# Attention output product moved from split float32r operands to one fp32 matmul, with the setup weight buffers re-placed in SBUF

A Trainium2 kernel in raw Bass, reviewed for correctness before it was run.

## The reference

~~~python
import numpy as np
import jax
import jax.numpy as jnp
def _softmax(x, axis=-1):
    return jax.nn.softmax(x, axis=axis)
def _gelu(x):
    return jax.nn.gelu(x, approximate=True)
def _silu(x):
    return jax.nn.silu(x)
def _sigmoid(x):
    return jax.nn.sigmoid(x)
def _layernorm(x, axis=-1, eps=1e-05):
    m = jnp.mean(x, axis=axis, keepdims=True)
    v = jnp.var(x, axis=axis, keepdims=True)
    return (x - m) / jnp.sqrt(v + eps)
def _scatter_add(tgt, idx, src, axis=0):
    return tgt.at[idx].add(src)
def _segment_sum(src, seg, n):
    return jax.ops.segment_sum(src, seg, n)
kernel_name = 'mk_cond_seq_d1_seqx_r2_5cddd0'
def setup_inputs(seed: int=0):
    np.random.seed(seed)
    _w = jnp.asarray
    def _rec_inputs():
        import jax
        import jax.numpy as jnp
        _rk = jax.random.key(seed)
        x = 7.22e-05 + 1 * jax.random.normal(jax.random.fold_in(_rk, 1), (64, 128, 512), jnp.float32)
        _lenS = 128 - jax.random.randint(jax.random.fold_in(_rk, 7), (64,), 0, max(1, 128 // 4) + 1, jnp.int32)
        _lenS2 = 128 - jax.random.randint(jax.random.fold_in(_rk, 8), (64,), 0, max(1, 128 // 4) + 1, jnp.int32)
        cond_1024 = 0.0061147 + 1.02565 * jax.random.normal(jax.random.fold_in(_rk, 11), (64, 512), jnp.float32)
        return (x, cond_1024)
    x, cond_1024 = _rec_inputs()
    def _L0_cond_setup():
        import jax, jax.numpy as jnp
        import numpy as np
        DIM = 512
        MLP_RATIO = 4
        EPS = 1e-06
        def rmsnorm(x, w):
            return x * jax.lax.rsqrt(jnp.mean(x * x, axis=-1, keepdims=True) + EPS) * w
        def film(x, cond, w, b):
            ss = cond @ w + b
            scale, shift = jnp.split(ss, 2, axis=-1)
            return x * (1.0 + scale[:, None, :]) + shift[:, None, :]
        key = jax.random.key(seed)
        ks = jax.random.split(key, 16)
        B, N, D = (4, 1024, DIM)
        H = D * MLP_RATIO
        s = lambda fan_in: 1.0 / np.sqrt(fan_in)
        return {'x': jax.random.normal(ks[0], (B, N, D), jnp.float32), 'cond': jax.random.normal(ks[1], (B, D), jnp.float32), 'norm1_w': jnp.ones((D,), jnp.float32), 'film1_w': jax.random.normal(ks[2], (D, 2 * D), jnp.float32) * s(D), 'film1_b': jnp.zeros((2 * D,), jnp.float32), 'q_w': jax.random.normal(ks[3], (D, D), jnp.float32) * s(D), 'q_b': jnp.zeros((D,), jnp.float32), 'k_w': jax.random.normal(ks[4], (D, D), jnp.float32) * s(D), 'k_b': jnp.zeros((D,), jnp.float32), 'v_w': jax.random.normal(ks[5], (D, D), jnp.float32) * s(D), 'v_b': jnp.zeros((D,), jnp.float32), 'proj_w': jax.random.normal(ks[6], (D, D), jnp.float32) * s(D), 'proj_b': jnp.zeros((D,), jnp.float32), 'norm2_w': jnp.ones((D,), jnp.float32), 'film2_w': jax.random.normal(ks[7], (D, 2 * D), jnp.float32) * s(D), 'film2_b': jnp.zeros((2 * D,), jnp.float32), 'mlp_w1': jax.random.normal(ks[8], (D, H), jnp.float32) * s(D), 'mlp_b1': jnp.zeros((H,), jnp.float32), 'mlp_w2': jax.random.normal(ks[9], (H, D), jnp.float32) * s(H), 'mlp_b2': jnp.zeros((D,), jnp.float32)}
    _L0_cond_all = _L0_cond_setup()
    _L0_cond_in = {k: v for k, v in _L0_cond_all.items() if k in ('norm1_w', 'film1_w', 'film1_b', 'q_w', 'q_b', 'k_w', 'k_b', 'v_w', 'v_b', 'proj_w', 'proj_b', 'norm2_w', 'film2_w', 'film2_b', 'mlp_w1', 'mlp_b1', 'mlp_w2', 'mlp_b2')}
    del _L0_cond_all
    return {'x': x, 'cond_1024': cond_1024, 'L0_cond_norm1_w': _L0_cond_in['norm1_w'], 'L0_cond_film1_w': _L0_cond_in['film1_w'], 'L0_cond_film1_b': _L0_cond_in['film1_b'], 'L0_cond_q_w': _L0_cond_in['q_w'], 'L0_cond_q_b': _L0_cond_in['q_b'], 'L0_cond_k_w': _L0_cond_in['k_w'], 'L0_cond_k_b': _L0_cond_in['k_b'], 'L0_cond_v_w': _L0_cond_in['v_w'], 'L0_cond_v_b': _L0_cond_in['v_b'], 'L0_cond_proj_w': _L0_cond_in['proj_w'], 'L0_cond_proj_b': _L0_cond_in['proj_b'], 'L0_cond_norm2_w': _L0_cond_in['norm2_w'], 'L0_cond_film2_w': _L0_cond_in['film2_w'], 'L0_cond_film2_b': _L0_cond_in['film2_b'], 'L0_cond_mlp_w1': _L0_cond_in['mlp_w1'], 'L0_cond_mlp_b1': _L0_cond_in['mlp_b1'], 'L0_cond_mlp_w2': _L0_cond_in['mlp_w2'], 'L0_cond_mlp_b2': _L0_cond_in['mlp_b2']}
def reference(x, cond_1024, L0_cond_norm1_w, L0_cond_film1_w, L0_cond_film1_b, L0_cond_q_w, L0_cond_q_b, L0_cond_k_w, L0_cond_k_b, L0_cond_v_w, L0_cond_v_b, L0_cond_proj_w, L0_cond_proj_b, L0_cond_norm2_w, L0_cond_film2_w, L0_cond_film2_b, L0_cond_mlp_w1, L0_cond_mlp_b1, L0_cond_mlp_w2, L0_cond_mlp_b2):
    import jax
    import jax.numpy as jnp
    def _L0_cond_ref(x, cond, norm1_w, film1_w, film1_b, q_w, q_b, k_w, k_b, v_w, v_b, proj_w, proj_b, norm2_w, film2_w, film2_b, mlp_w1, mlp_b1, mlp_w2, mlp_b2):
        import jax, jax.numpy as jnp
        import numpy as np
        DIM = 512
        MLP_RATIO = 4
        EPS = 1e-06
        def rmsnorm(x, w):
            return x * jax.lax.rsqrt(jnp.mean(x * x, axis=-1, keepdims=True) + EPS) * w
        def film(x, cond, w, b):
            ss = cond @ w + b
            scale, shift = jnp.split(ss, 2, axis=-1)
            return x * (1.0 + scale[:, None, :]) + shift[:, None, :]
        B, N, D = x.shape
        x_in = x
        h = film(rmsnorm(x, norm1_w), cond, film1_w, film1_b)
        Q = h @ q_w + q_b
        K = h @ k_w + k_b
        V = h @ v_w + v_b
        scores = jnp.einsum('bnd,bmd->bnm', Q, K) * D ** (-0.5)
        attn = jax.nn.softmax(scores, axis=-1)
        out = jnp.einsum('bnm,bmd->bnd', attn, V)
        x = x_in + (out @ proj_w + proj_b)
        x_in = x
        h = film(rmsnorm(x, norm2_w), cond, film2_w, film2_b)
        h = jax.nn.gelu(h @ mlp_w1 + mlp_b1, approximate=False) @ mlp_w2 + mlp_b2
        return x_in + h
    x = _L0_cond_ref(x, cond_1024, L0_cond_norm1_w, L0_cond_film1_w, L0_cond_film1_b, L0_cond_q_w, L0_cond_q_b, L0_cond_k_w, L0_cond_k_b, L0_cond_v_w, L0_cond_v_b, L0_cond_proj_w, L0_cond_proj_b, L0_cond_norm2_w, L0_cond_film2_w, L0_cond_film2_b, L0_cond_mlp_w1, L0_cond_mlp_b1, L0_cond_mlp_w2, L0_cond_mlp_b2)
    return x
_drawn_inputs = setup_inputs
def setup_inputs(seed=0):
    import zlib
    import numpy as np
    out = dict(_drawn_inputs(seed))
    spreads = {'L0_cond_norm1_w': (1.0, 0.2),
     'L0_cond_film1_b': (0.0, 0.1),
     'L0_cond_q_b': (0.0, 0.1),
     'L0_cond_k_b': (0.0, 0.1),
     'L0_cond_v_b': (0.0, 0.1),
     'L0_cond_proj_b': (0.0, 0.1),
     'L0_cond_norm2_w': (1.0, 0.2),
     'L0_cond_film2_b': (0.0, 0.1),
     'L0_cond_mlp_b1': (0.0, 0.1),
     'L0_cond_mlp_b2': (0.0, 0.1)}
    factors = {}
    for name, (base, spread) in spreads.items():
        noise = np.random.default_rng([zlib.crc32(name.encode()), seed]).standard_normal(out[name].shape)
        drawn = base * np.exp(spread * noise) if base else spread * noise
        out[name] = jnp.asarray(drawn.astype(out[name].dtype))
    for name, factor in factors.items():
        out[name] = (out[name] * factor).astype(out[name].dtype)
    return out
~~~

## The kernel before

This version passed the check below.

Parts that the change does not touch are left out, as marked.

~~~python
from contextlib import ExitStack
import concourse.bass as bass
from concourse import mybir
F32 = mybir.dt.float32
F32R = mybir.dt.float32r
ACT = mybir.ActivationFunctionType
ALU = mybir.AluOpType
AX_X = mybir.AxisListType.X
P = 128
EPS = 1e-6
GB = 4
TOK = GB * P
WARM_UP = 10
STAGE = 2
BLK = 32
def column_map(KD, KH):
    at, out = 0, {}
    for name, n in (("n1", KD), ("f1b", 2 * KD), ("bq", KD), ("bk", KD), ("bv", KD),
                    ("n2", KD), ("f2b", 2 * KD), ("b1", KH)):
        out[name] = (at, at + n)
        at += n
    return out
def split3(hi_a, lo_a, hi_b, lo_b):
    return ((hi_a, hi_b), (hi_a, lo_b), (lo_a, hi_b))
def wait_used(engine, sem, uses):
    if not isinstance(uses, int) or uses > 0:
        engine.wait_ge(sem, uses)
def group_pairs(engine, pairs, body):
    for p in range(2):
# ... lines 30 to 35 left out
def cond_block_kernel(nc, x, xT, cols, rows, condT, wqT, wkT, wq, wk, wvT, wp, f1w, f2w, w1, w2, out, x2):
    B, N, D = x.shape
    H = w1.shape[1]
    KD, KH = D // P, H // P
    GROUPS = B // GB
    PAIRS = GROUPS // 2
    SCALE = float(D) ** -0.5
    assert P // BLK == KD and N == P and KD == GB and D == TOK and KH % 4 == 0
    cmap = column_map(KD, KH)
    with ExitStack() as ctx:
        def tensor(stack, name, shape, dt=F32):
            return stack.enter_context(nc.sbuf_tensor(name, shape, dt))
        def sem(name):
            return ctx.enter_context(nc.semaphore(name))
        def sems(name, n):
            return [sem(f"{name}{i}") for i in range(n)]
        def keep(name, shape, dt=F32):
            return tensor(ctx, name, shape, dt)
        vecs = keep("vecs", [P, cols.shape[1]])
        ident = keep("ident", [P, P])
# ... lines 56 to 62 left out
        coef = keep("coef", [P, 2 * KD, GB])
        h_hi = [keep(f"h_hi{p}", [P, KD, TOK], F32R) for p in range(2)]
        h_lo = [keep(f"h_lo{p}", [P, KD, TOK], F32R) for p in range(2)]
        with ExitStack() as early:
            xT_in = tensor(early, "xT_in", [P, KD, TOK])
        with ExitStack() as early:
            x_norm = [tensor(early, f"x_norm{r}", [P, D]) for r in range(2)]
            h_mlp = [tensor(early, f"h_mlp{r}", [P, KD, P]) for r in range(2)]
        x_row = keep("x_row", [P, D])
        blocks = keep("blocks", [P, D // BLK, 2, BLK])
        h_half = keep("h_half", [P, P // BLK, KD, 2, BLK])
        stage = [keep(f"stage{r}", [P, D]) for r in range(STAGE)]
        with ExitStack() as early:
            wqT_sb, wkT_sb, wvT_sb, wp_sb = (tensor(early, n, [P, KD, D]) for n in ("wqT", "wkT", "wvT", "wp"))
            f1w_sb, f2w_sb = (tensor(early, n, [P, KD, 2 * D]) for n in ("f1w", "f2w"))
        with ExitStack() as early:
            wqT_lo, wkT_lo, wvT_lo, wp_lo = (tensor(early, n, [P, KD, D], F32R)
                                             for n in ("wqT_lo", "wkT_lo", "wvT_lo", "wp_lo"))
        w1_hi, w1_lo = keep("w1_hi", [P, KD, H], F32R), keep("w1_lo", [P, KD, H], F32R)
        with ExitStack() as attn:
            def own(name, shape, dt=F32):
                return tensor(attn, name, shape, dt)
            qk_hi, qk_lo, vp_hi, vp_lo = (own(n, [P, KD, D], F32R) for n in ("qk_hi", "qk_lo", "vp_hi", "vp_lo"))
            film1 = own("film1", [P, 2 * KD, B])
            attn_bias = own("attn_bias", [P, D])
            wk_bq, wq_bk, bq_bk_terms = (own(n, [P, KD]) for n in ("wk_bq", "wq_bk", "bq_bk_terms"))
            bq_bk = own("bq_bk", [P, 1])
            h = own("h", [P, KD, TOK])
            key_bias = own("key_bias", [P, TOK])
            v_hi, v_lo = own("v_hi", [P, GB, D], F32R), own("v_lo", [P, GB, D], F32R)
            probs = own("probs", [P, GB, P])
            top, exp_bias, den, rden = (own(n, [P, GB]) for n in ("top", "exp_bias", "den", "rden"))
            pT_hi, pT_lo = own("pT_hi", [P, TOK], F32R), own("pT_lo", [P, TOK], F32R)
            with ExitStack() as early:
                condT_sb = tensor(early, "condT", [P, KD, B])
                row_hi, row_lo = (tensor(early, n, [P, D], F32R) for n in ("row_hi", "row_lo"))
                bp_wide = tensor(early, "bp_wide", [P, D])
                one_plus = tensor(early, "one_plus", [P, 2, KD])
            g = own("g", [P, KD, TOK])
        w2_hi, w2_lo = keep("w2_hi", [P, KH, D], F32R), keep("w2_lo", [P, KH, D], F32R)
        act_full = [keep(f"act_full{r}", [P, TOK]) for r in range(2)]
        act_hi = [keep(f"act_hi{r}", [P, TOK], F32R) for r in range(2)]
        act_lo = [keep(f"act_lo{r}", [P, TOK], F32R) for r in range(2)]
        def bank(name, shape):
            return ctx.enter_context(nc.psum_tensor(name, shape, F32))
        ring = [bank(f"ring{r}", [P, D]) for r in range(4)]
        turn = [bank(f"turn{r}", [P, KD, P]) for r in range(2)]
        score = bank("score", [P, GB, P])
        pT = bank("pT", [P, TOK])
        vec = score[:].rearrange("p b t -> p (b t)")
        film_ps = pT[:].rearrange("p (j b) -> p j b", j=2 * KD)
        hidden = [vec, pT[:]]
        loads = ("vecs", "condT", "f1w_shift", "f2w", "bp", "b2", "bq_row", "bk_row")
        loaded = {n: sem("loaded_" + n) for n in loads}
        qk_loaded = sems("qk_loaded", KD)
        f1w_loaded = sems("f1w_loaded", KD)
        wq_loaded, wk_loaded = sem("wq_loaded"), sem("wk_loaded")
        ident_zero, ident_done, const_done, warmed = (
            sem(n) for n in ("ident_zero", "ident_done", "const_done", "warmed"))
        row_added, row_hi_done, row_lo_done = (sem(n) for n in ("row_added", "row_hi_done", "row_lo_done"))
        prod_full, prod_hi, prod_lo = (sems(n, KD) for n in ("prod_full", "prod_hi", "prod_lo"))
        vec_done, row_full, row_read = (sem(n) for n in ("vec_done", "row_full", "row_read"))
        film_full, film_read, one_plus_done, bq_bk_done = (
            sem(n) for n in ("film_full", "film_read", "one_plus_done", "bq_bk_done"))
        wv_loaded = sems("wv_loaded", KD)
        weights_hi, weights_lo = sem("weights_hi"), sem("weights_lo")
        ones_r_done = sem("ones_r_done")
        xT_loaded, rstd_hi_done, rstd_lo_done, diag_done, spread, x_scaled, h_done = (
            sem(n) for n in ("xT_loaded", "rstd_hi_done", "rstd_lo_done", "diag_done", "spread", "x_scaled", "h_done"))
        h_last_done = sem("h_last_done")
        x_loaded, stored = ([sems(f"{n}{p}_", GB) for p in range(2)] for n in ("x_loaded", "stored"))
        summed, eps_added, rstd_done, normed, biased = (
            sem(n) for n in ("summed", "eps_added", "rstd_done", "normed", "biased"))
        turn_full, modulated = sems("turn_full", 2), sems("modulated", 2)
        transposed, moved = sem("transposed"), sem("moved")
        coef_ready, h_hi_done, h_lo_done = sem("coef_ready"), sem("h_hi_done"), sem("h_lo_done")
        ring_full, ring_read = sems("ring_full", 4), sems("ring_read", 4)
        key_bias_done, v_hi_done, scored, top_done, bias_done, exp_done = (
            sem(n) for n in ("key_bias_done", "v_hi_done", "scored", "top_done", "bias_done", "exp_done"))
        pT_full, pT_hi_done, pT_read, rden_done = (sem(n) for n in ("pT_full", "pT_hi_done", "pT_read", "rden_done"))
        piece_loaded, piece_hi, pieces_split = sems("piece_loaded", STAGE), sem("piece_hi"), sem("pieces_split")
        hidden_full, hidden_read = sems("hidden_full", 2), sems("hidden_read", 2)
        act_hi_done, act_lo_done, act_used = sems("act_hi_done", 2), sems("act_lo_done", 2), sems("act_used", 2)
        total_full, total_read = sems("total_full", GB), sems("total_read", GB)
        xT_chunks = xT.rearrange("(k p) n -> p k n", p=P)
        x_groups, x2_groups, out_groups = (a.rearrange("(g b) t d -> g t b d", b=GB) for a in (x, x2, out))
        def col(name):
            a, b = cmap[name]
            return vecs[:, a:b]
        def tokens(b):
            return slice(b * P, (b + 1) * P)
        wqT_hi, wkT_hi, wvT_hi, wp_hi = h_hi[1], h_lo[1], v_hi, v_lo
        wq_sb, wk_sb, bk_row, bq_row = wqT_sb, wkT_sb, stage[0], stage[1]
        row_terms = key_bias
        diag_hi, diag_lo = pT_hi, pT_lo
        square = turn[1][:].rearrange("p k t -> p (k t)")
        def before_mlp(n):
            return isinstance(n, int) and n == GROUPS - 1
        def piece(w_1, w_2, t):
            if t < KH:
                return w_1[:, :, t * P:(t + 1) * P]
            return w_2[:, t - KH, :].rearrange("p (a n) -> p a n", a=KD)
        def pool_low(n):
            return () if w1_pieces(n) else range(KD // 2)
        def stage_of(t):
            return stage[t % STAGE][:].rearrange("p (a n) -> p a n", a=KD)
        W1_AT = {n: range(c * KH // 4, (c + 1) * KH // 4) for c, n in enumerate((0, 1, GROUPS - 2, GROUPS - 1))}
        def w1_pieces(n):
            return W1_AT.get(n, ()) if isinstance(n, int) else ()
        SUM_AT, NORM_AT, FILM_AT, SPLIT_AT = 3, (4, 9), (8, 13), (9, 14)
        MOVES = (P // BLK) ** 2
        def h_mlp_of(n, b):
            if isinstance(n, int) and n == 0:
                return h_mlp[b % 2][:].rearrange("p k (t s) -> p k t s", s=BLK)
            return h_half[:, :, :, b % 2, :].rearrange("p t k s -> p k t s")
        def h_part(part, b):
            return part[:, :, tokens(b)].rearrange("p k (t s) -> p k t s", s=BLK)
        block = ctx.enter_context(nc.Block())
        @block.sync
        def _(sp):
# ... lines 183 to 186 left out
            def load_xT(n):
                sp.dma_start(xT_in[:], xT_chunks[:, :, bass.ds(TOK * n, TOK)]).then_inc(xT_loaded, 16)
            def load_piece(t):
                if t >= STAGE:
# ... lines 191 to 197 left out
            for j in range(KD):
                sp.dma_start(f1w_sb[:, :, tokens(j)], chunked(f1w)[:, :, tokens(j)]).then_inc(f1w_loaded[j], 16)
            for k in range(KD):
                sp.dma_start(wqT_sb[:, k, :], wqT[tokens(k), :]).then_inc(qk_loaded[k], 16)
                sp.dma_start(wkT_sb[:, k, :], wkT[tokens(k), :]).then_inc(qk_loaded[k], 16)
            sp.dma_start(vecs[:], cols).then_inc(loaded["vecs"], 16)
            sp.dma_start(f1w_sb[:, :, D:2 * D], chunked(f1w)[:, :, D:2 * D]).then_inc(loaded["f1w_shift"], 16)
            for k in range(KD):
                sp.dma_start(wvT_sb[:, k, :], wvT[tokens(k), :]).then_inc(wv_loaded[k], 16)
                sp.dma_start(wp_sb[:, k, :], wp[tokens(k), :]).then_inc(wv_loaded[k], 16)
            for b in range(GB):
                load(0, x_groups, 0, b)
# ... lines 210 to 219 left out
            def attention(n, p, i):
# ... lines 221 to 228 left out
                for b in range(GB):
                    sp.wait_ge(ring_read[b], 3 * n + 3)
                    sp.dma_start(x2_groups[n][:, b, :], x_in[p][:, b, :]).then_inc(stored[p][b], 16)
                if isinstance(i, int) and n == GROUPS - 1:
# ... lines 233 to 272 left out
        def _(pool):
# ... lines 274 to 291 left out
            def diagonals(m):
# ... lines 293 to 296 left out
                nc.gpsimd.tensor_tensor(rstd_lo[:], rstd[:], rstd_hi[:].bitcast(F32),
                                        ALU.subtract).then_inc(rstd_lo_done, 1)
                for part, diag in ((rstd_hi, diag_hi), (rstd_lo, diag_lo)):
                    if part is rstd_lo:
# ... lines 301 to 308 left out
            def split_piece(t):
# ... lines 310 to 312 left out
                nc.gpsimd.tensor_tensor(piece(w1_lo, w2_lo, t), stage_of(t), piece(w1_hi, w2_hi, t).bitcast(F32),
                                        ALU.subtract).then_inc(pieces_split, 1)
            def h_low(m, p, k):
                pool.wait_ge(h_hi_done, KD * m + k + 1)
                nc.gpsimd.tensor_tensor(h_lo[p][:, k, :], h[:, k, :], h_hi[p][:, k, :].bitcast(F32),
                                        ALU.subtract).then_inc(h_lo_done, 1)
            def attention(n, p, i):
                norm(n + 1)
# ... lines 321 to 330 left out
            def mlp(n, p, i):
                late = []
                if isinstance(n, int) and n == 0:
                    for b in range(GB):
                        pool.wait_ge(ring_read[b], 3 * GROUPS)
                    for t in range(KH, KH + KH // 2):
                        split_piece(t)
# ... lines 338 to 354 left out
        def _(pe):
            def product(bank_ap, steps, full):
                for t, (a, b) in enumerate(steps):
                    mm = pe.matmul(bank_ap, a, b, start=t == 0, stop=t == len(steps) - 1)
                if full is not None:
                    mm.then_inc(full, 1)
            def spread_rstd(m):
# ... lines 362 to 364 left out
                pe.matmul(rows_ps, ones_r[:], diag_hi[:], start=True, stop=False)
                pe.matmul(rows_ps, ones_r[:], diag_lo[:], start=False, stop=True).then_inc(spread, 1)
            def transpose_x(b):
                r = b % 2
# ... lines 369 to 376 left out
            def setup():
# ... lines 378 to 401 left out
                for k in range(KD):
                    if k == KD - 1:
                        pe.wait_ge(ones_r_done, 1)
                        spread_rstd(0)
                    weight_product(1, k, wvT_hi, wvT_lo, wp_hi, wp_lo)
                pe.wait_ge(row_hi_done, 1)
                pe.wait_ge(row_lo_done, 1)
                product(vec, [(ones_r[:], row_hi[:]), (ones_r[:], row_lo[:])], row_full)
                pe.wait_ge(loaded["f2w"], 16)
                pe.wait_ge(film_read, 2 * KD)
                for j in range(2 * KD):
                    film_product(f2w_sb, j)
            def g_product(n, p):
# ... lines 415 to 418 left out
                for j in range(KD):
                    if isinstance(n, int) and n == 0:
                        pe.wait_ge(prod_lo[j], 2)
                    wait_used(pe, ring_read[j], 3 * n)
                    for k in range(KD):
                        pe.matmul(ring[j][:], qk_hi[:, k, tokens(j)], h_hi[p][:, k, :], start=k == 0, stop=False)
                        pe.matmul(ring[j][:], qk_lo[:, k, tokens(j)], h_hi[p][:, k, :], start=False, stop=False)
                    pe.wait_ge(h_lo_done, GB * n + GB)
                    for k in range(KD):
                        mm = pe.matmul(ring[j][:], qk_hi[:, k, tokens(j)], h_lo[p][:, k, :],
                                       start=False, stop=k == KD - 1)
                    mm.then_inc(ring_full[j], 1)
            def v_product(n, p, b):
                pe.wait_ge(ring_read[b], 3 * n + 1)
                product(ring[b][:], [t for k in range(KD) for t in split3(
                    h_hi[p][:, k, tokens(b)], h_lo[p][:, k, tokens(b)], vp_hi[:, k, :], vp_lo[:, k, :])], ring_full[b])
            def scores(n):
                for j in range(KD):
                    pe.wait_ge(ring_read[j], 3 * n + 1)
                pe.wait_ge(key_bias_done, KD * n + KD)
                if isinstance(n, int) and n == 0:
                    pe.wait_ge(row_read, 1)
                    pe.wait_ge(ones_r_done, 1)
                wait_used(pe, exp_done, GB * n)
                for b in range(GB):
                    product(score[:, b, :],
                            [(g[:, k, tokens(b)], h[:, k, tokens(b)]) for k in range(KD)]
                            + [(key_bias[:, tokens(b)], ones_r[:].bitcast(F32))], scored if b == GB - 1 else None)
            def transpose_probs(n):
                pe.wait_ge(exp_done, GB * n + GB)
                if isinstance(n, int) and n == 0:
                    pe.wait_ge(film_read, 4 * KD)
                wait_used(pe, pT_read, n)
                for b in range(GB):
                    mm = pe.transpose(pT[:, tokens(b)], probs[:, b, :], ident[:])
                mm.then_inc(pT_full, 1)
            def output(n, b):
                pe.wait_ge(pT_read, n + 1)
                pe.wait_ge(ring_read[b], 3 * n + 2)
                product(ring[b][:], split3(pT_hi[:, tokens(b)], pT_lo[:, tokens(b)], v_hi[:, b, :], v_lo[:, b, :]),
                        ring_full[b])
            def attention(n, p, i):
                g_product(n, p)
                v_product(n, p, 0)
                scores(n)
                if not before_mlp(n):
                    spread_rstd(n + 1)
                v_product(n, p, 1)
                if before_mlp(n):
                    pe.wait_ge(x_scaled, KD * GROUPS)
                    transpose_x(0)
                    transpose_x(1)
                v_product(n, p, 2)
                if before_mlp(n):
                    transpose_x(2)
                    transpose_x(3)
                transpose_probs(n)
                v_product(n, p, 3)
                for b in range(GB):
                    output(n, b)
            def up(n, p, j):
                if j == 0:
                    pe.wait_ge(h_hi_done, GB * (GROUPS + n) + GB)
                    pe.wait_ge(h_lo_done, GB * (GROUPS + n) + GB)
                    if isinstance(n, int) and n == 0:
                        pe.wait_ge(exp_done, GB * GROUPS)
                        pe.wait_ge(pT_read, GROUPS)
                        pe.wait_ge(pieces_split, KH)
                wait_used(pe, hidden_read[j % 2], KH // 2 * n + j // 2)
                product(hidden[j % 2], [t for k in range(KD) for t in split3(
                    w1_hi[:, k, tokens(j)], w1_lo[:, k, tokens(j)], h_hi[p][:, k, :], h_lo[p][:, k, :])],
                    hidden_full[j % 2])
            def down(n, j):
# ... lines 492 to 495 left out
                if isinstance(n, int) and n == GROUPS - 1 and j == KH - 1:
                    pe.wait_ge(act_lo_done[r], use + 1)
                    for b in range(GB):
                        for t, (a, w) in enumerate(split3(act_hi[r][:, tokens(b)], act_lo[r][:, tokens(b)],
                                                          w2_hi[:, j, :], w2_lo[:, j, :])):
                            mm = pe.matmul(ring[b][:], a, w, start=False, stop=t == 2)
                        mm.then_inc(total_full[b], 1)
                    return
                for b in range(GB):
                    if j == 0:
                        wait_used(pe, total_read[b], n)
                    pe.matmul(ring[b][:], act_hi[r][:, tokens(b)], w2_hi[:, j, :], start=j == 0, stop=False)
                    pe.matmul(ring[b][:], act_hi[r][:, tokens(b)], w2_lo[:, j, :], start=False, stop=False)
                pe.wait_ge(act_lo_done[r], use + 1)
                for b in range(GB):
# ... lines 511 to 527 left out
        def _(act):
# ... lines 529 to 535 left out
            def modulate_last(m):
# ... lines 537 to 539 left out
                for b in range(GB):
                    last = nc.scalar.activation(h[:, k, tokens(b)], xT_in[:, k, tokens(b)], ACT.Identity,
                                                bias=coef[:, KD + k, b:b + 1], scale=coef[:, k, b:b + 1])
                last.then_inc(h_last_done, 1)
            def h_high(m, p, k):
                if k < KD - 1:
                    act.wait_ge(h_done, (KD - 1) * m + k + 1)
                else:
                    act.wait_ge(h_last_done, m + 1)
                nc.scalar.copy(h_hi[p][:, k, :], h[:, k, :]).then_inc(h_hi_done, 1)
            def h_high_mlp(n, p, b):
                act.wait_ge(modulated[b % 2], 2 * n + b // 2 + 1)
                nc.scalar.copy(h_part(h_hi[p], b), h_mlp_of(n, b)).then_inc(h_hi_done, 1)
            def modulate(n, b):
                act.wait_ge(coef_ready, GROUPS + n + 1)
                if isinstance(n, int) and n == 0:
                    act.wait_ge(turn_full[1], b // 2 + 1)
                    act.wait_ge(h_lo_done, GB * GROUPS + b - 1)
                    source = turn[1][:].rearrange("p k (t s) -> p k t s", s=BLK)
                else:
                    act.wait_ge(moved, 16 * MOVES * (2 * n - 2 + b // 2 + 1))
                    source = h_mlp_of(n, b)
                for k in range(KD):
                    last = nc.scalar.activation(h_mlp_of(n, b)[:, k], source[:, k], ACT.Identity,
                                                bias=coef[:, KD + k, b:b + 1], scale=coef[:, k, b:b + 1])
                last.then_inc(modulated[1], 1)
            def high_part(w, hi, c):
                act.wait_ge(prod_full[c], w + 1)
                nc.scalar.copy(hi[:, c, :], ring[c][:]).then_inc(prod_hi[c], 1)
            def v_high(n, b):
                act.wait_ge(ring_full[b], 3 * n + 2)
                nc.scalar.copy(v_hi[:, b, :], ring[b][:]).then_inc(v_hi_done, 1)
            def attention(n, p, i):
                for j in range(KD):
                    act.wait_ge(ring_full[j], 3 * n + 1)
                    nc.scalar.activation(g[:, j, :], ring[j][:], ACT.Identity,
                                         bias=wk_bq[:, j:j + 1]).then_inc(ring_read[j], 1)
                    if j >= 1:
                        sum_squares(n + 1, 1 - p, i + p, j - 1)
                sum_squares(n + 1, 1 - p, i + p, GB - 1)
                v_high(n, 0)
                act.wait_ge(bias_done, n + 1)
                for b in range(GB):
                    nc.scalar.activation(probs[:, b, :], score[:, b, :], ACT.Exp, bias=exp_bias[:, b:b + 1],
                                         scale=SCALE, accum_out=den[:, b:b + 1]).then_inc(exp_done, 1)
                v_high(n, 1)
                if before_mlp(n):
                    modulate(0, 1)
                    h_high_mlp(0, 1 - p, 0)
                    h_high_mlp(0, 1 - p, 1)
                    v_high(n, 2)
                    modulate(0, 3)
                else:
                    modulate_last(n + 1)
                    h_high(n + 1, 1 - p, 0)
                    h_high(n + 1, 1 - p, 1)
                    v_high(n, 2)
                act.wait_ge(pT_full, n + 1)
                nc.scalar.copy(pT_hi[:], pT[:]).then_inc(pT_hi_done, 1)
                if before_mlp(n):
                    h_high_mlp(0, 1 - p, 2)
                    v_high(n, 3)
                    h_high_mlp(0, 1 - p, 3)
                else:
                    h_high(n + 1, 1 - p, 2)
                    v_high(n, 3)
                    h_high(n + 1, 1 - p, 3)
            def gelu(n, j):
                r, use = j % 2, KH // 2 * n + j // 2
                act.wait_ge(hidden_full[r], use + 1)
                if r == 0:
                    wait_used(act, act_used[0], use)
                elif j == 1:
                    wait_used(act, total_full[GB - 1], n)
                else:
                    act.wait_ge(act_used[1], (KH // 2 - 1) * n + j // 2)
                b1 = col("b1")[:, j:j + 1]
                nc.scalar.activation(act_hi[r][:], hidden[r], ACT.Gelu, bias=b1).then_inc(act_hi_done[r], 1)
                nc.scalar.activation(act_full[r][:], hidden[r], ACT.Gelu, bias=b1).then_inc(hidden_read[r], 1)
            def mlp(n, p, i):
                last = isinstance(n, int) and n == GROUPS - 1
                if isinstance(n, int) and n == 0:
                    for b in range(GB):
                        act.wait_ge(ring_read[b], 3 * GROUPS)
                for j in range(KH):
                    gelu(n, j)
# ... lines 626 to 630 left out
                    if not last and j in SPLIT_AT:
                        for b in range(2):
                            h_high_mlp(n + 1, 1 - p, 2 * SPLIT_AT.index(j) + b)
            for w, part_loaded, pairs in ((0, qk_loaded, ((wqT_hi, wqT_sb), (wkT_hi, wkT_sb))),
                                          (1, wv_loaded, ((wvT_hi, wvT_sb), (wp_hi, wp_sb)))):
                for k in range(KD):
                    act.wait_ge(part_loaded[k], 32)
                    for hi, src in pairs:
                        nc.scalar.copy(hi[:, k, :], src[:, k, :]).then_inc(weights_hi, 1)
            for c in range(KD):
                high_part(0, qk_hi, c)
# ... lines 642 to 644 left out
            act.wait_ge(row_added, KD)
            nc.scalar.copy(row_hi[:], row_terms[:]).then_inc(row_hi_done, 1)
            modulate_last(0)
            for k in range(KD):
# ... lines 649 to 657 left out
        def _(dve):
# ... lines 659 to 671 left out
            def h_low_attn(m, p, k):
                dve.wait_ge(h_hi_done, KD * m + k + 1)
                dve.tensor_tensor(h_lo[p][:, k, :], h[:, k, :], h_hi[p][:, k, :].bitcast(F32),
                                  ALU.subtract).then_inc(h_lo_done, 1)
            def normalize(p, b):
                dve.wait_ge(rstd_done, GROUPS + 1)
# ... lines 678 to 707 left out
            def h_low(n, p, b):
                dve.wait_ge(h_hi_done, GB * (GROUPS + n) + b + 1)
                dve.tensor_tensor(h_part(h_lo[p], b), h_mlp_of(n, b), h_part(h_hi[p][:].bitcast(F32), b),
                                  ALU.subtract).then_inc(h_lo_done, 1)
            def low_part(w, hi, lo, c):
                dve.wait_ge(prod_hi[c], w + 1)
                dve.tensor_tensor(lo[:, c, :], ring[c][:], hi[:, c, :].bitcast(F32),
                                  ALU.subtract).then_inc(prod_lo[c], 1)
            def film_coefs(f, film, bias, norm_w):
                dve.wait_ge(film_full, f + 1)
# ... lines 718 to 722 left out
            def weights_low(w, k, a_sb, a_hi, a_lo, b_sb, b_hi, b_lo):
                dve.wait_ge(weights_hi, 2 * (KD * w + k) + 2)
                for src, hi, lo in ((a_sb, a_hi, a_lo), (b_sb, b_hi, b_lo)):
                    dve.tensor_tensor(lo[:, k, :], src[:, k, :], hi[:, k, :].bitcast(F32),
                                      ALU.subtract).then_inc(weights_lo, 1)
            def add_row_terms(k):
                dve.wait_ge(wv_loaded[k], 32)
# ... lines 730 to 740 left out
            def setup():
                for k in range(KD):
                    weights_low(0, k, wqT_sb, wqT_hi, wqT_lo, wkT_sb, wkT_hi, wkT_lo)
                dve.wait_ge(loaded["vecs"], 16)
                dve.tensor_tensor_reduce(bq_bk_terms[:], col("bq"), col("bk"), 1.0, 0.0, ALU.mult, ALU.add,
# ... lines 746 to 748 left out
                for k in range(KD):
# ... lines 750 to 752 left out
                    add_row_terms(k)
                    weights_low(1, k, wvT_sb, wvT_hi, wvT_lo, wp_sb, wp_hi, wp_lo)
                dve.wait_ge(one_plus_done, 2)
                film_coefs(0, film1, "f1b", "n1")
                dve.wait_ge(film_read, 2 * KD)
                take_coef(0, film1, 0)
                dve.wait_ge(row_hi_done, 1)
                dve.tensor_tensor(row_lo[:], row_terms[:], row_hi[:].bitcast(F32), ALU.subtract).then_inc(row_lo_done, 1)
                for k in range(KD):
                    scale_x(0, k)
# ... lines 763 to 772 left out
                dve.wait_ge(loaded["bp"], 16)
                dve.tensor_tensor(attn_bias[:], vec, bp_wide[:], ALU.add).then_inc(row_read, 1)
                dve.wait_ge(loaded["bk_row"], 16)
                dve.wait_ge(wq_loaded, 16)
                row_sums(wq_sb, bk_row, wq_bk)
                film_coefs(1, film2, "f2b", "n2")
                dve.wait_ge(vec_done, 2 * KD)
                dve.wait_ge(bq_bk_done, 1)
                key_terms(0)
            def key_terms(m):
                dve.wait_ge(h_done, (KD - 1) * m + KD - 1)
                dve.wait_ge(h_last_done, m + 1)
                dve.tensor_scalar(key_bias[:], h[:, 0, :], wq_bk[:, 0:1], bq_bk[:], ALU.mult,
                                  ALU.add).then_inc(key_bias_done, 1)
                for k in range(1, KD):
                    dve.wait_ge(key_bias_done, KD * m + k)
                    dve.scalar_tensor_tensor(key_bias[:], h[:, k, :], wq_bk[:, k:k + 1], key_bias[:],
                                             ALU.mult, ALU.add).then_inc(key_bias_done, 1)
            def v_low(n, b):
                dve.wait_ge(v_hi_done, GB * n + b + 1)
                dve.tensor_tensor(v_lo[:, b, :], ring[b][:], v_hi[:, b, :].bitcast(F32),
                                  ALU.subtract).then_inc(ring_read[b], 1)
            def attention(n, p, i):
                q = 1 - p
                to_mlp = before_mlp(n)
                if to_mlp:
                    normalize(q, 0)
                    normalize(q, 1)
                v_low(n, 0)
                dve.wait_ge(scored, n + 1)
                dve.tensor_reduce(top[:], score[:], AX_X, ALU.max).then_inc(top_done, 1)
                dve.wait_ge(top_done, n + 1)
                dve.tensor_scalar(exp_bias[:], top[:], -SCALE, None, ALU.mult).then_inc(bias_done, 1)
                if to_mlp:
                    take_coef(GROUPS, film2, 0)
                else:
                    take_coef(n + 1, film1, n + 1)
                if to_mlp:
                    normalize(q, 2)
                    modulate(0, 0)
                    normalize(q, 3)
                    v_low(n, 1)
                    h_low(0, q, 0)
                else:
                    for k in range(KD):
                        scale_x(n + 1, k)
                    for k in range(KD - 1):
                        modulate_attn(n + 1, k)
                if to_mlp:
                    dve.wait_ge(exp_done, GB * n + GB)
                    dve.reciprocal(rden[:], den[:]).then_inc(rden_done, 1)
                    h_low(0, q, 1)
                    modulate(0, 2)
                dve.wait_ge(pT_hi_done, n + 1)
                dve.tensor_tensor(pT_lo[:], pT[:], pT_hi[:].bitcast(F32), ALU.subtract).then_inc(pT_read, 1)
                if not to_mlp:
                    v_low(n, 1)
                    dve.wait_ge(exp_done, GB * n + GB)
                    dve.reciprocal(rden[:], den[:]).then_inc(rden_done, 1)
                v_low(n, 2)
                if to_mlp:
                    h_low(0, q, 2)
                else:
                    if not pool_low(n):
                        h_low_attn(n + 1, q, 0)
                v_low(n, 3)
                dve.wait_ge(rden_done, n + 1)
                dve.wait_ge(biased, n + 1)
                for b in range(GB):
                    if b == 1:
                        if to_mlp:
                            h_low(0, q, 3)
                        else:
                            for k in range(1, KD):
                                if k not in pool_low(n):
                                    h_low_attn(n + 1, q, k)
                    dve.wait_ge(ring_full[b], 3 * n + 3)
                    dve.scalar_tensor_tensor(x_in[p][:, b, :], ring[b][:], rden[:, b:b + 1], x_in[p][:, b, :],
                                             ALU.mult, ALU.add).then_inc(ring_read[b], 1)
                if not to_mlp:
                    key_terms(n + 1)
            def mlp(n, p, i):
                q = 1 - p
                last = isinstance(n, int) and n == GROUPS - 1
                for j in range(KH):
                    r, use = j % 2, KH // 2 * n + j // 2
                    dve.wait_ge(hidden_read[r], use + 1)
                    dve.tensor_tensor(act_lo[r][:], act_full[r][:], act_hi[r][:].bitcast(F32),
                                      ALU.subtract).then_inc(act_lo_done[r], 1)
                    if last:
                        continue
# ... lines 864 to 874 left out
                for b in range(GB):
                    dve.wait_ge(total_full[b], n + 1)
                    dve.tensor_tensor(x_in[p][:, b, :], ring[b][:], x_in[p][:, b, :], ALU.add).then_inc(total_read[b], 1)
            setup()
            group_pairs(dve, PAIRS, attention)
            group_pairs(dve, PAIRS, mlp)
def kernel(**inputs):
    import numpy as np
    import concourse.bacc as bacc
    from concourse.bass_utils import run_bass_kernel_spmd
    def get(name):
# ... lines 886 to 906 left out
    args = [nc.dram_tensor(k, v.shape, mybir.dt.from_np(v.dtype), kind="ExternalInput").ap()
            for k, v in arrays.items()]
    shape = arrays["x_dram"].shape
    out = nc.dram_tensor("out_dram", shape, F32, kind="ExternalOutput").ap()
    x2 = nc.dram_tensor("x2_scratch", shape, F32, kind="Internal").ap()
# ... lines 912 to 915 left out
~~~

## The change

The change replaces the three-term float32r product of probabilities and values with a single fp32 matmul per batch element. ScalarE copies each value bank to `v` and the transposed probabilities to `pT_sb`, and signals `ring_read` and `pT_read` itself, so the VectorE low-part subtractions and two semaphores go away. The high parts of the value and projection weights, which used to borrow `v_hi` and `v_lo`, get a setup-only region that the attention buffers reuse. The rstd diagonals get tensors of their own, `diag_hi` and `diag_lo`.

~~~diff
--- before.py
+++ after.py
@@ -88,12 +88,15 @@
             wk_bq, wq_bk, bq_bk_terms = (own(n, [P, KD]) for n in ("wk_bq", "wq_bk", "bq_bk_terms"))
             bq_bk = own("bq_bk", [P, 1])
             h = own("h", [P, KD, TOK])
             key_bias = own("key_bias", [P, TOK])
-            v_hi, v_lo = own("v_hi", [P, GB, D], F32R), own("v_lo", [P, GB, D], F32R)
+            with ExitStack() as early:
+                wvT_hi, wp_hi = (tensor(early, n, [P, KD, D], F32R) for n in ("wvT_hi", "wp_hi"))
+            v = own("v", [P, GB, D])
             probs = own("probs", [P, GB, P])
             top, exp_bias, den, rden = (own(n, [P, GB]) for n in ("top", "exp_bias", "den", "rden"))
-            pT_hi, pT_lo = own("pT_hi", [P, TOK], F32R), own("pT_lo", [P, TOK], F32R)
+            pT_sb = own("pT_sb", [P, TOK])
+            diag_hi, diag_lo = own("diag_hi", [P, TOK], F32R), own("diag_lo", [P, TOK], F32R)
             with ExitStack() as early:
                 condT_sb = tensor(early, "condT", [P, KD, B])
                 row_hi, row_lo = (tensor(early, n, [P, D], F32R) for n in ("row_hi", "row_lo"))
                 bp_wide = tensor(early, "bp_wide", [P, D])
@@ -136,11 +139,11 @@
         turn_full, modulated = sems("turn_full", 2), sems("modulated", 2)
         transposed, moved = sem("transposed"), sem("moved")
         coef_ready, h_hi_done, h_lo_done = sem("coef_ready"), sem("h_hi_done"), sem("h_lo_done")
         ring_full, ring_read = sems("ring_full", 4), sems("ring_read", 4)
-        key_bias_done, v_hi_done, scored, top_done, bias_done, exp_done = (
-            sem(n) for n in ("key_bias_done", "v_hi_done", "scored", "top_done", "bias_done", "exp_done"))
-        pT_full, pT_hi_done, pT_read, rden_done = (sem(n) for n in ("pT_full", "pT_hi_done", "pT_read", "rden_done"))
+        key_bias_done, scored, top_done, bias_done, exp_done = (
+            sem(n) for n in ("key_bias_done", "scored", "top_done", "bias_done", "exp_done"))
+        pT_full, pT_read, rden_done = (sem(n) for n in ("pT_full", "pT_read", "rden_done"))
         piece_loaded, piece_hi, pieces_split = sems("piece_loaded", STAGE), sem("piece_hi"), sem("pieces_split")
         hidden_full, hidden_read = sems("hidden_full", 2), sems("hidden_read", 2)
         act_hi_done, act_lo_done, act_used = sems("act_hi_done", 2), sems("act_lo_done", 2), sems("act_used", 2)
         total_full, total_read = sems("total_full", GB), sems("total_read", GB)
@@ -150,12 +153,11 @@
             a, b = cmap[name]
             return vecs[:, a:b]
         def tokens(b):
             return slice(b * P, (b + 1) * P)
-        wqT_hi, wkT_hi, wvT_hi, wp_hi = h_hi[1], h_lo[1], v_hi, v_lo
+        wqT_hi, wkT_hi = h_hi[1], h_lo[1]
         wq_sb, wk_sb, bk_row, bq_row = wqT_sb, wkT_sb, stage[0], stage[1]
         row_terms = key_bias
-        diag_hi, diag_lo = pT_hi, pT_lo
         square = turn[1][:].rearrange("p k t -> p (k t)")
         def before_mlp(n):
             return isinstance(n, int) and n == GROUPS - 1
         def piece(w_1, w_2, t):
@@ -454,10 +456,9 @@
                 mm.then_inc(pT_full, 1)
             def output(n, b):
                 pe.wait_ge(pT_read, n + 1)
                 pe.wait_ge(ring_read[b], 3 * n + 2)
-                product(ring[b][:], split3(pT_hi[:, tokens(b)], pT_lo[:, tokens(b)], v_hi[:, b, :], v_lo[:, b, :]),
-                        ring_full[b])
+                product(ring[b][:], [(pT_sb[:, tokens(b)], v[:, b, :])], ring_full[b])
             def attention(n, p, i):
                 g_product(n, p)
                 v_product(n, p, 0)
                 scores(n)
@@ -565,45 +566,45 @@
                 last.then_inc(modulated[1], 1)
             def high_part(w, hi, c):
                 act.wait_ge(prod_full[c], w + 1)
                 nc.scalar.copy(hi[:, c, :], ring[c][:]).then_inc(prod_hi[c], 1)
-            def v_high(n, b):
+            def keep_v(n, b):
                 act.wait_ge(ring_full[b], 3 * n + 2)
-                nc.scalar.copy(v_hi[:, b, :], ring[b][:]).then_inc(v_hi_done, 1)
+                nc.scalar.copy(v[:, b, :], ring[b][:]).then_inc(ring_read[b], 1)
             def attention(n, p, i):
                 for j in range(KD):
                     act.wait_ge(ring_full[j], 3 * n + 1)
                     nc.scalar.activation(g[:, j, :], ring[j][:], ACT.Identity,
                                          bias=wk_bq[:, j:j + 1]).then_inc(ring_read[j], 1)
                     if j >= 1:
                         sum_squares(n + 1, 1 - p, i + p, j - 1)
                 sum_squares(n + 1, 1 - p, i + p, GB - 1)
-                v_high(n, 0)
+                keep_v(n, 0)
                 act.wait_ge(bias_done, n + 1)
                 for b in range(GB):
                     nc.scalar.activation(probs[:, b, :], score[:, b, :], ACT.Exp, bias=exp_bias[:, b:b + 1],
                                          scale=SCALE, accum_out=den[:, b:b + 1]).then_inc(exp_done, 1)
-                v_high(n, 1)
+                keep_v(n, 1)
                 if before_mlp(n):
                     modulate(0, 1)
                     h_high_mlp(0, 1 - p, 0)
                     h_high_mlp(0, 1 - p, 1)
-                    v_high(n, 2)
+                    keep_v(n, 2)
                     modulate(0, 3)
                 else:
                     modulate_last(n + 1)
                     h_high(n + 1, 1 - p, 0)
                     h_high(n + 1, 1 - p, 1)
-                    v_high(n, 2)
+                    keep_v(n, 2)
                 act.wait_ge(pT_full, n + 1)
-                nc.scalar.copy(pT_hi[:], pT[:]).then_inc(pT_hi_done, 1)
+                nc.scalar.copy(pT_sb[:], pT[:]).then_inc(pT_read, 1)
                 if before_mlp(n):
                     h_high_mlp(0, 1 - p, 2)
-                    v_high(n, 3)
+                    keep_v(n, 3)
                     h_high_mlp(0, 1 - p, 3)
                 else:
                     h_high(n + 1, 1 - p, 2)
-                    v_high(n, 3)
+                    keep_v(n, 3)
                     h_high(n + 1, 1 - p, 3)
             def gelu(n, j):
                 r, use = j % 2, KH // 2 * n + j // 2
                 act.wait_ge(hidden_full[r], use + 1)
@@ -787,19 +788,14 @@
                 for k in range(1, KD):
                     dve.wait_ge(key_bias_done, KD * m + k)
                     dve.scalar_tensor_tensor(key_bias[:], h[:, k, :], wq_bk[:, k:k + 1], key_bias[:],
                                              ALU.mult, ALU.add).then_inc(key_bias_done, 1)
-            def v_low(n, b):
-                dve.wait_ge(v_hi_done, GB * n + b + 1)
-                dve.tensor_tensor(v_lo[:, b, :], ring[b][:], v_hi[:, b, :].bitcast(F32),
-                                  ALU.subtract).then_inc(ring_read[b], 1)
             def attention(n, p, i):
                 q = 1 - p
                 to_mlp = before_mlp(n)
                 if to_mlp:
                     normalize(q, 0)
                     normalize(q, 1)
-                v_low(n, 0)
                 dve.wait_ge(scored, n + 1)
                 dve.tensor_reduce(top[:], score[:], AX_X, ALU.max).then_inc(top_done, 1)
                 dve.wait_ge(top_done, n + 1)
                 dve.tensor_scalar(exp_bias[:], top[:], -SCALE, None, ALU.mult).then_inc(bias_done, 1)
@@ -810,9 +806,8 @@
                 if to_mlp:
                     normalize(q, 2)
                     modulate(0, 0)
                     normalize(q, 3)
-                    v_low(n, 1)
                     h_low(0, q, 0)
                 else:
                     for k in range(KD):
                         scale_x(n + 1, k)
@@ -822,21 +817,16 @@
                     dve.wait_ge(exp_done, GB * n + GB)
                     dve.reciprocal(rden[:], den[:]).then_inc(rden_done, 1)
                     h_low(0, q, 1)
                     modulate(0, 2)
-                dve.wait_ge(pT_hi_done, n + 1)
-                dve.tensor_tensor(pT_lo[:], pT[:], pT_hi[:].bitcast(F32), ALU.subtract).then_inc(pT_read, 1)
                 if not to_mlp:
-                    v_low(n, 1)
                     dve.wait_ge(exp_done, GB * n + GB)
                     dve.reciprocal(rden[:], den[:]).then_inc(rden_done, 1)
-                v_low(n, 2)
                 if to_mlp:
                     h_low(0, q, 2)
                 else:
                     if not pool_low(n):
                         h_low_attn(n + 1, q, 0)
-                v_low(n, 3)
                 dve.wait_ge(rden_done, n + 1)
                 dve.wait_ge(biased, n + 1)
                 for b in range(GB):
                     if b == 1:
~~~

## The check

The check is the build for the chip, then a run in the instruction-level simulator with its race detector on. The run must end, and the outputs must be finite and agree with the reference within bounds. The ways it can end:

A. it passes
B. a data race: two accesses to the same memory (SBUF, PSUM or DRAM) that nothing orders, a PSUM bank conflict among them
C. a semaphore race: a wait that different increments can meet, or an increment or clear that is not ordered with a wait and can change what the wait sees
D. deadlock or hang: instructions wait on each other for ever, whether the build finds the cycle, the simulator stops, or the run times out
E. NaN or inf turns up in an output or on the way
F. wrong values: finite, but they differ from the reference by more than the check allows
G. a read of memory that was never written or still holds another tile's data, or an access out of bounds
H. the build refuses the kernel: no space, an operand or instruction that the hardware rules do not allow, or a check of the builder such as low-precision accumulation
I. the chip stops the program with an error

## The review, before the run

**SBUF placement (least trusted).** A tensor entered on an `early` stack is freed when the block closes, and the next allocations take its bytes. The kernel already relies on this: `wqT_lo` lies over `wqT_sb` and is computed in place.

The change puts `wvT_hi, wp_hi` on such a stack, 8 KiB each per partition. Counting from the start of `wvT_hi`:
- `wvT_hi` takes 0–8K and `wp_hi` takes 8–16K, one 2 KiB row per chunk k.
- `v` takes 0–8K and `probs` takes 8–10K.
- `top, exp_bias, den, rden` take about 64 bytes.
- `pT_sb` takes about 10K+64 to 12K+64.
- `diag_hi` takes about 12K+64 to 14K+64, which is nearly all of `wp_hi[:, 2, :]` and the first 16 elements of chunk 3.
- `diag_lo` takes about 14K+64 to 16K+64, which is the rest of `wp_hi[:, 3, :]`.

Padding of the four small tensors would shift these figures slightly without removing the overlap.

`v`, `probs`, the statistics and `pT_sb` are first written in `attention(0)`. ScalarE's reads of the finished value-weight product banks come before that, so those overlays are safe. The diagonals are different because they are needed during setup. PE runs `if k == KD - 1: ... spread_rstd(0)` and then `weight_product(1, k, wvT_hi, wvT_lo, wp_hi, wp_lo)`. GpSimd must therefore have written both diagonals before the last weight product reads `wp_hi[:, 3, :]`.

**Is there any ordering?** GpSimd's write of `diag_hi` must come after PE's read of `wp_hi[:, 2, :]` in weight product 2. The completion signal of that accumulation, `prod_full`, can only come with the last chunk, which PE issues after `spread_rstd(0)`. `spread_rstd(0)` itself needs the diagonals. GpSimd thus has no PE signal that covers weight product 2 and precedes the diagonals.

VectorE's `weights_low(1, k, ...)` also reads `wp_hi[:, k, :]`. The visible code shows no wait in the GpSimd path for it. ScalarE's copies into `wp_hi` may be ordered through the sum of squares, but those lines are not shown.

Even under lucky timing, weight product 3 reads rstd residuals where projection weights should be. Before the change, `diag_hi, diag_lo = pT_hi, pT_lo` lay apart from `v_hi, v_lo`, so the conflict is new.

**ring_read counts.** Each group adds three per bank: the ScalarE `g` activation, ScalarE `keep_v`, and the VectorE output. PE waits `3 * n + 1` before the value product and `3 * n + 2` before `output`. VectorE waits `ring_full[b], 3 * n + 3`. These are consistent.

**pT_read.** There is one increment per group, now from ScalarE after `pT_full`. PE waits for n before the transposes and n+1 before `output`. `up` waits for GROUPS before using that bank. This is safe.

**Reuse of v and pT_sb.** `keep_v(n + 1, b)` waits for a value product that PE issues after `output(n, b)`. The `pT_sb` copy waits for transposes issued after the previous outputs. Both are safe.

**Deadlock.** VectorE loses waits and gains none. ScalarE's sequence keeps its length and its waits. In the last attention group, `modulate(0, 3)` needs two VectorE low parts whose ScalarE inputs come earlier. No cycle appears.

**WAR after removing `v_low`.** `h_low_attn` and `modulate_attn` still follow `scored >= n + 1`, which lies behind the previous group's PE reads. `den` and `rden` remain ordered by `bias_done` and `exp_done`. Safe.

**Build, space and names.** Attention falls to about 70 KiB, under the 76 KiB of `w2` plus activations that overlay it. An fp32 by fp32 matmul is already used in `scores`. The shown code has no remaining use of the removed names. One output is 512 fp32 columns, which is one bank.

**Numerics.** The fp32 product is no worse than the split. The overlap is the only source of wrong numbers found.

Chances: A 2%, B 88%, C 1%, D 1%, E 1%, F 4%, G 2%, H 1%, I 0%.

Forecast: B

## The result

The version failed with a data race.

~~~text
RaceCondition: Single-core race (core 0)
WRITE(wp_hi) without proper synchronization with prior op READ(probs) which is Pool instruction #11, but this WRITE is only synchronized with Pool instructions through #4.
Prior Instruction I-730 :  PL TensorCopy wait:S[const_done]>=3 out=[dt.float32r@ones_r_set:[[128, 128], [1, 128]]] in=[dt.float32@probs_set:[[512, 128], [1, 128]]]  update:S[ones_r_done]++1
Current Instruction I-5021 : ACT TensorCopy out=[dt.float32r@wp_hi_set:[[2048, 128], [1, 512]]] in=[dt.float32@wp_set:[[2048, 128], [1, 512]]]  update:S[weights_hi]++1
~~~

## The repair

A later version passed the same check. Against the failing version:

~~~diff
--- before.py
+++ after.py
@@ -85,29 +85,30 @@
             qk_hi, qk_lo, vp_hi, vp_lo = (own(n, [P, KD, D], F32R) for n in ("qk_hi", "qk_lo", "vp_hi", "vp_lo"))
             film1 = own("film1", [P, 2 * KD, B])
             attn_bias = own("attn_bias", [P, D])
             wk_bq, wq_bk, bq_bk_terms = (own(n, [P, KD]) for n in ("wk_bq", "wq_bk", "bq_bk_terms"))
             bq_bk = own("bq_bk", [P, 1])
             h = own("h", [P, KD, TOK])
             key_bias = own("key_bias", [P, TOK])
             with ExitStack() as early:
                 wvT_hi, wp_hi = (tensor(early, n, [P, KD, D], F32R) for n in ("wvT_hi", "wp_hi"))
-            v = own("v", [P, GB, D])
+            v, g = own("v", [P, GB, D]), own("g", [P, KD, TOK])
             probs = own("probs", [P, GB, P])
             top, exp_bias, den, rden = (own(n, [P, GB]) for n in ("top", "exp_bias", "den", "rden"))
+            with ExitStack() as early:
+                row_lo = tensor(early, "row_lo", [P, D], F32R)
             pT_sb = own("pT_sb", [P, TOK])
             diag_hi, diag_lo = own("diag_hi", [P, TOK], F32R), own("diag_lo", [P, TOK], F32R)
             with ExitStack() as early:
                 condT_sb = tensor(early, "condT", [P, KD, B])
-                row_hi, row_lo = (tensor(early, n, [P, D], F32R) for n in ("row_hi", "row_lo"))
+                row_hi = tensor(early, "row_hi", [P, D], F32R)
                 bp_wide = tensor(early, "bp_wide", [P, D])
                 one_plus = tensor(early, "one_plus", [P, 2, KD])
-            g = own("g", [P, KD, TOK])
         w2_hi, w2_lo = keep("w2_hi", [P, KH, D], F32R), keep("w2_lo", [P, KH, D], F32R)
         act_full = [keep(f"act_full{r}", [P, TOK]) for r in range(2)]
         act_hi = [keep(f"act_hi{r}", [P, TOK], F32R) for r in range(2)]
         act_lo = [keep(f"act_lo{r}", [P, TOK], F32R) for r in range(2)]
         def bank(name, shape):
             return ctx.enter_context(nc.psum_tensor(name, shape, F32))
         ring = [bank(f"ring{r}", [P, D]) for r in range(4)]
         turn = [bank(f"turn{r}", [P, KD, P]) for r in range(2)]
         score = bank("score", [P, GB, P])
~~~

## Which parts matter

Each of these was run through the same check:

- only the part of the repair at lines 94 to 97 (from `v = own("v", [P, GB, D])`) of the failing version: was refused by the build ("ValueError: Tensor name 'row_lo' already used (TensorDebugInfo(tensor_name='row_lo', format='NC', shape=VecI64([128, 512]))) /   line 904, in kernel: cond_block_kernel(nc, *args, out, x2) /   line 103, in cond_block_kernel: row_hi, row_lo = (tensor(early, n, [P, D], F32R) for n in ("row_hi", "row_lo"))")

## Why

**The fault.** The change gives the high weight parts a setup-only region, `wvT_hi, wp_hi = (tensor(early, n, [P, KD, D], F32R) ...)`. The stack closes at once, so the next tensors take the same bytes.

Counted from the start of `wvT_hi`, each of the two weight tensors is 4 × 512 × 4 = 8 KiB per partition. `v` is also 8 KiB and covers `wvT_hi`. `probs` is 2 KiB, so it lies at 8–10 KiB, on `wp_hi[:, 0, :]`.

`probs` is not idle during setup. The tool shows a Pool TensorCopy that reads 128 columns of each 512-column row of `probs` and writes `ones_r`. Before the change this was harmless, because `wp_hi` was `v_lo`, a separate tensor.

**How the message arises.** The ACT write is `nc.scalar.copy(hi[:, k, :], src[:, k, :]).then_inc(weights_hi, 1)` with `hi` being `wp_hi`. By the offsets it is the trip w = 1, k = 0. Its own wait, `act.wait_ge(part_loaded[k], 32)`, covers only the weight DMAs.

The checker found ACT synchronized with Pool only through #4, while the read of `probs` is Pool instruction #11. In the simulated run the read came first, but nothing forces that order.

**A second overlap, not reported.** The same arithmetic puts `diag_hi` and `diag_lo` on `wp_hi` chunks 2 and 3. PE runs `spread_rstd(0)`, which reads both diagonals, before its last `weight_product(1, k, wvT_hi, wvT_lo, wp_hi, wp_lo)`. Those bytes therefore have two uses in setup, and no printed wait keeps the uses apart. The run stopped at `probs`, so this pair was neither confirmed nor refuted.

**What the repair does.** `v, g = own("v", [P, GB, D]), own("g", [P, KD, TOK])` puts 16 KiB of late-written tensors over the 16 KiB of `wvT_hi` and `wp_hi`. `probs`, `pT_sb` and both diagonals now start beyond that region.

`v` and `g` are safe there. ScalarE writes them from ring banks of `attention`, which PE fills only after the weight products. For `g` in group 0, PE also waits `pe.wait_ge(prod_lo[j], 2)`. This cures the fault, since the conflicting bytes no longer coincide. No wait was added.

Removing the later `g = own("g", [P, KD, TOK])` is the other half of that move. The `row_lo` lines do not touch the reported pair. They move `row_lo` onto the bytes of `pT_sb`, probably because the last setup block no longer has `g` behind it to share space with. The evidence does not show whether that was needed to fit.

**The partial run.** Lines 94 to 97 alone were refused because `row_lo` was declared twice. That shows only that the `row_lo` lines belong together. It says nothing about the race.

A smaller edit would be the `g` move alone, with `row_hi, row_lo` left as they were (not run; space unchecked). A wait on `ones_r_done` before ACT's w = 1 copies would order the reported pair but leave the diagonals on `wp_hi` (not run).

## On a chip

It could do harm: if ScalarE's copy landed after `probs` was filled and before GpSimd's read, `ones_r` would hold projection weights, and the rstd spread, the row product and the key-bias term would be wrong. This rests on the code's lack of an ordering wait and on the Trainium skill's "Trainium Architecture — The Big Picture", which says engines run independently and that unsynchronized access to the same memory is a real hazard. In the simulated order the read came first, so the reported pair need not go wrong in every run.

## The review in hindsight

The letter was right, and so was the region. The deciding step was placing the tensors by size over `wvT_hi` and `wp_hi` and asking which of them setup already uses. The layout it drew, with `probs` at 8–10K, agrees with the tool's pair.

It cleared that very pair, though: "`v`, `probs`, the statistics and `pT_sb` are first written in `attention(0)`. ... so those overlays are safe." For `v` and `pT_sb` this could be checked, because both names are new and the diff shows every use. `probs` is an older name, and the GpSimd setup that reads it is among the lines left out, so the statement was an assumption presented as a finding. The kernel's habit of borrowing buffers in setup, as in `row_terms = key_bias`, was a reason to mark it open.

The race it did name, the diagonals against `wp_hi` chunks 2 and 3, rests on the layout, the printed PE order and GpSimd lines that are partly left out; it was not what the checker reported, and no run tested it alone. The repair removes that overlap as well.

## What to carry to other kernels

When a scratch tensor is placed on bytes that later tensors reuse, lay out the offsets and list every use of each tensor above it, setup uses included. A tensor named for the main loop may serve as scratch earlier, as `probs` did here. Check that each tensor covering the region is first used, setup uses included, provably after the scratch's last read and write on every engine, or that waits order its uses and the scratch's on the bytes they share so that neither is overwritten while its data is still to be read. A tensor name that predates the change needs a search of the whole kernel, not only of the diff.
